# A change to a kernel

A Trainium2 kernel in raw Bass. Each change is traced through the code before it is run; then its result is given, and at the end why.

## The kernel

This version passes the check below.

~~~python
from contextlib import ExitStack
import concourse.bass as bass
from concourse import mybir
F32 = mybir.dt.float32
I32 = mybir.dt.int32
ALU = mybir.AluOpType
ACT = mybir.ActivationFunctionType
AXIS_X = mybir.AxisListType.X
P = 128
Q = 32
GATHER_FIRST = 22
Z_SLOTS = 5
ZP_SLOTS = 3
WARM_L0, WARM_FIRST_X = 7, 5
NAT, SWP = 0, 1
def cin_tower(nc, dense_t, ids, tables, w0, w1, w2, wt1, bt1, wt2, bt2, wt3, out):
    DENSE, B = dense_t.shape
    M, H, K = w0.shape
    D = tables[0].shape[1]
    TILES = B // P
    HALVES = 2
    ND = D // HALVES
    N = ND * P
    NH = N // 2
    ROW = D * P
    CH = M // 4
    PAIRS = CH // 2
    CH0 = (M // 2) * M // P
    PAIRS0 = CH0 // 2
    EXTRA = P // (M // 2)
    NE = N // EXTRA
    F1 = wt1.shape[1]
    F2 = wt2.shape[1]
    JC1, JC2 = F1 // P, F2 // P
    GRP = M * D // P
    HG, HM, HALF = GRP // 2, M // 2, GRP // 2 * P
    BLOCKS = TILES * HALVES
    LAST = BLOCKS - 1
    assert M == 32 and K == 64 and HALVES == 2
    def pool_l1(b):
        return (3,) if b == 0 else (0, 1)
    def pool_l2(b):
        return (3,)
    def gathers(b):
        return (4, 1, 19) if b == 0 else (12, 2, 4) if b == 1 else (12, 2, 2)
    def l1_phases(b):
        return (NAT, SWP) if b == 0 else (SWP, NAT)
    def l1_dve(b):
        return [(v, j) for v in l1_phases(b) for j in range(PAIRS) if not (v == NAT and j in pool_l1(b))]
    def l2_dve(b):
        return [(v, j) for v in (NAT, SWP) for j in range(PAIRS) if not (v == NAT and j in pool_l2(b))]
    def l1_order(b):
        if b == 0:
            return [(NAT, 0), (NAT, 1), (NAT, 2), (SWP, 0), (SWP, 1), (SWP, 2), (NAT, 3), (SWP, 3)]
        return [(NAT, 0), (NAT, 1), (SWP, 0), (SWP, 1), (SWP, 2), (SWP, 3), (NAT, 2), (NAT, 3)]
    def l2_order(b):
        return [(NAT, 0), (NAT, 1), (NAT, 2), (SWP, 0), (NAT, 3), (SWP, 1), (SWP, 2), (SWP, 3)]
    z_before = {}
    count = 0
    for i in range(PAIRS0):
        z_before[0, 0, i] = count
        count += 1
    for b in range(BLOCKS):
        for v, j in l1_dve(b):
            z_before[1, b, v, j] = count
            count += 1
        if b < LAST:
            for i in range(PAIRS0):
                z_before[0, b + 1, i] = count
                count += 1
        for v, j in l2_dve(b):
            z_before[2, b, v, j] = count
            count += 1
    zp_before = {}
    count = 0
    for b in range(BLOCKS):
        for l, pairs in ((1, pool_l1(b)), (2, pool_l2(b))):
            for j in pairs:
                zp_before[l, b, j] = count
                count += 1
    def l1_phase_end(b, v):
        return max(z_before[1, b, w, j] for w, j in l1_dve(b) if w == v) + 1
    def l0_end(b):
        return z_before[0, b, PAIRS0 - 1] + 1
    def l2_phase_end(b, v):
        return max(z_before[2, b, w, j] for w, j in l2_dve(b) if w == v) + 1
    def zp_end(l, b):
        return zp_before[l, b, (pool_l1(b) if l == 1 else pool_l2(b))[-1]] + 1
    PER_TILE = z_before[2, 5, NAT, 0] - z_before[2, 3, NAT, 0]
    ZP_PER_TILE = zp_before[1, 4, 0] - zp_before[1, 2, 0]
    assert PER_TILE % Z_SLOTS == 0 and ZP_PER_TILE % ZP_SLOTS == 0
    def blk(t, k):
        return 2 * t + k if isinstance(t, int) else 2 + k
    def since(t, per_tile):
        return 0 if isinstance(t, int) else per_tile * (t - 1)
    def is_last(t, k):
        return isinstance(t, int) and 2 * t + k == LAST
    with ExitStack() as ctx:
        def sb(name, shape, dt=F32):
            return ctx.enter_context(nc.sbuf_tensor(name, shape, dt))
        def ps(name, shape):
            return ctx.enter_context(nc.psum_tensor(name, shape, F32))
        def sem(name):
            return ctx.enter_context(nc.semaphore(name))
        x0t = nc.dram_tensor("x0t", [TILES * 2 * M, ROW], F32, kind="Internal")
        w0h = nc.dram_tensor("w0h", [M * 2 * H, K], F32, kind="Internal")
        w0m = nc.dram_tensor("w0m", [2 * M * H, K], F32, kind="Internal")
        x0b = [sb(f"x0b_{s}", [P, CH, N]) for s in range(HALVES)]
        x0_rep = sb("x0_rep", [P, N])
        x0_rot = sb("x0_rot", [P, CH0, N])
        x0_lo = sb("x0_lo", [P, NE])
        x0_hi = sb("x0_hi", [P, NE])
        z_dve = sb("z_dve", [P, Z_SLOTS, 2, N])
        z_pool = sb("z_pool", [P, ZP_SLOTS, 2, N])
        z_extra = sb("z_extra", [P, NE])
        xs = sb("xs", [P, N])
        zrelu = [sb(f"zrelu{l}", [P, NH]) for l in range(3)]
        zacc = [sb(f"zacc{l}", [P, NH]) for l in range(3)]
        zsum = [sb("zsum01", [2 * K, P]), sb("zsum2_dense", [K + DENSE, P])]
        sel = sb("sel", [P, K])
        w_sym = sb("w_sym", [P, CH0, K])
        w_symb = z_pool[:, 0, 0, 0:CH0 * K].rearrange("p (c k) -> p c k", k=K)
        diag_scale = sb("diag_scale", [P, 1])
        extra_mask = sb("extra_mask", [P, EXTRA])
        w_ex = sb("w_ex", [P, K])
        w_exb = sb("w_exb", [P, K])
        w_extra = sb("w_extra", [P, EXTRA, K])
        w_cin = [sb(f"w_cin{i}", [P, 2, CH, K]) for i in range(2)]
        wt1_rows = [2 * K, K + DENSE]
        wt1_in = [z_pool[0:wt1_rows[i], 1, i, 0:F1] for i in range(2)]
        wt2_in = z_pool[:, 2, 0, 0:JC1 * F2].rearrange("p (c j) -> p c j", j=F2)
        wt1_s = [sb(f"wt1_{i}", [wt1_rows[i], JC1, P]) for i in range(2)]
        wt2_s = sb("wt2_s", [P, JC1, JC2, P])
        wt3_s = sb("wt3_s", [P, JC2])
        bt1_s = sb("bt1_s", [P, JC1])
        bt2_s = sb("bt2_s", [P, JC2])
        ids_all = sb("ids_all", [P, TILES, M], I32)
        emb = sb("emb", [P, M * D])
        emb_t = sb("emb_t", [P, GRP, P])
        ident = sb("ident", [P, P])
        h1 = sb("h1", [P, JC1, P])
        h2 = sb("h2", [P, JC2, P])
        y_row = sb("y_row", [1, P])
        acc = [ps(f"acc{i}", [P, NH]) for i in range(3)]
        xq = [ps(f"xq{i}", [P, N]) for i in range(2)]
        psm = ps("psm", [P, 512])
        ids_in = sem("ids_in")
        dense_in = sem("dense_in")
        w0_copied = sem("w0_copied")
        w0_in = sem("w0_in")
        w1_in = sem("w1_in")
        w2_in = sem("w2_in")
        mlp_in = sem("mlp_in")
        mlp_ordered = sem("mlp_ordered")
        x0b_in = [[sem(f"x0b_in_{s}_{half}") for half in range(2)] for s in range(HALVES)]
        rep_in = sem("rep_in")
        rot_in = [sem(f"rot_in_{i}") for i in range(PAIRS0)]
        ext_in = sem("ext_in")
        x0t0_written = [sem(f"x0t0_written_{g}") for g in range(GRP)]
        x0t_written = sem("x0t_written")
        out_written = sem("out_written")
        ident_zeroed = sem("ident_zeroed")
        ident_ready = sem("ident_ready")
        gathered0 = [sem(f"gathered0_{g}") for g in range(GRP)]
        gathered = [sem(f"gathered_half{i}") for i in range(2)]
        emb_transposed = sem("emb_transposed")
        emb0_copied = sem("emb0_copied")
        emb_copied = sem("emb_copied")
        mask_ready = sem("mask_ready")
        w_summed = sem("w_summed")
        w_ready = sem("w_ready")
        z_made = sem("z_made")
        z_used = sem("z_used")
        zp_made = sem("zp_made")
        zp_used = sem("zp_used")
        ze_made = sem("ze_made")
        ze_used = sem("ze_used")
        x1_ready = [sem("x1_nat_ready"), sem("x1_swp_ready")]
        x2_ready = [sem("x2_nat_ready"), sem("x2_swp_ready")]
        rep_ready = sem("rep_ready")
        xs_x1_ready = sem("xs_x1_ready")
        xs_x2_ready = sem("xs_x2_ready")
        zacc_set = [sem(f"zacc{l}_set") for l in range(3)]
        zacc_added = [sem(f"zacc{l}_added") for l in range(3)]
        z_summed = sem("z_summed")
        zsum_ready = sem("zsum_ready")
        h1_done = sem("h1_done")
        h1_relu = sem("h1_relu")
        h2_done = sem("h2_done")
        h2_relu = sem("h2_relu")
        y_done = sem("y_done")
        y_copied = sem("y_copied")
        def x0b_ready(t, s, j):
            first = 2 * 4 * 16 if s == 0 else 4 * 16
            return x0b_in[s][j // 2], 4 * 16 * t + first
        def bank(k, i):
            return xq[(k + i) % 2]
        def l1_made(t, k, v):
            return z_made, l1_phase_end(blk(t, k), v) + since(t, PER_TILE)
        def l0_made(t, k):
            return z_made, l0_end(blk(t, k)) + since(t, PER_TILE)
        def l2_made(t, k, v):
            return z_made, l2_phase_end(blk(t, k), v) + since(t, PER_TILE)
        def pool_made(l, t, k):
            return zp_made, zp_end(l, blk(t, k)) + since(t, ZP_PER_TILE)
        def acc_done(l, t, k):
            if l == 0:
                return ze_used, 2 * t + k + 1
            b = blk(t, k)
            if l == 1:
                v, j = l1_order(b)[-1]
                return z_used, z_before[1, b, v, j] + 1 + since(t, PER_TILE)
            return z_used, l2_phase_end(b, SWP) + since(t, PER_TILE)
        block = ctx.enter_context(nc.Block())
        @block.sync
        def _(sp):
            def x0_rows(t, s, row, dims):
                return bass.AP(x0t, t * (2 * M * ROW) + (row * ROW + s * N), dims)
            def load_x0b(t, s, c0, c1):
                for r in range(4):
                    sp.dma_start(x0b[s][Q * r:Q * r + Q, c0:c1, :],
                                 x0_rows(t, s, r + 4 * c0, [[0, Q], [4 * ROW, c1 - c0], [1, N]])
                                 ).then_inc(x0b_in[s][c0 // (CH // 2)], 16)
            def load_l0(t, s):
                sp.dma_start(x0_rep[:, :], x0_rows(t, s, 0, [[ROW, M], [0, 4], [1, N]])).then_inc(rep_in, 16)
                for c in range(CH0):
                    sp.dma_start(x0_rot[:, c, :], x0_rows(t, s, c, [[ROW, M], [CH0 * ROW, 4], [1, N]])
                                 ).then_inc(rot_in[c // 2], 16)
                sp.dma_start(x0_lo[:, :],
                             x0_rows(t, s, 0, [[ROW, M // 2], [NE, EXTRA], [1, NE]])).then_inc(ext_in, 16)
                sp.dma_start(x0_hi[:, :],
                             x0_rows(t, s, M // 2, [[ROW, M // 2], [NE, EXTRA], [1, NE]])).then_inc(ext_in, 16)
            def load_dense(t):
                sp.dma_start(zsum[1][K:K + DENSE, :],
                             bass.AP(dense_t.tensor, t * P, [[B, DENSE], [1, P]])).then_inc(dense_in, 16)
            def body(t):
                first_tile, last_tile = isinstance(t, int) and t == 0, isinstance(t, int) and t == TILES - 1
                for k in range(2):
                    if not is_last(t, k):
                        if not (first_tile and k == 0):
                            sp.wait_ge(*l2_made(t, k - 1, SWP))
                            sp.wait_ge(*pool_made(2, t, k - 1))
                        for half in range(2):
                            load_x0b(t + k, 1 - k, CH // 2 * half, CH // 2 * (half + 1))
                    if first_tile and k == 0:
                        sp.wait_ge(*l0_made(0, 0))
                        sp.wait_ge(ze_made, 1)
                        load_l0(0, 1)
                    if not last_tile:
                        if k == 0:
                            sp.wait_ge(x0t_written, 64 * (t + 1))
                        sp.wait_ge(*l0_made(t, k + 1))
                        sp.wait_ge(ze_made, 2 * t + k + 2)
                        load_l0(t + 1, k)
                if not first_tile:
                    sp.wait_ge(h1_done, t)
                    load_dense(t)
            sp.dma_start(ids_all[:, :, :], ids.rearrange("(t p) f -> p t f", p=P)).then_inc(ids_in, 16)
            for l, (w, w_in) in enumerate(((w1, w1_in), (w2, w2_in))):
                for v in (NAT, SWP):
                    for r in range(4):
                        sp.dma_start(w_cin[l][Q * r:Q * r + Q, v, :, :],
                                     bass.AP(w.tensor, r * K * K + (r + v) % 2 * Q * K,
                                             [[K, Q], [4 * K * K, CH], [1, K]])).then_inc(w_in, 16)
            load_dense(0)
            for g in range(GRP):
                sp.wait_ge(x0t0_written[g], 32)
                if g == GRP - 1:
                    load_l0(0, 0)
                load_x0b(0, 0, 2 * g, 2 * g + 2)
            body(0)
            for t in range(1, TILES):
                body(t)
            sp.wait_ge(out_written, 16 * TILES)
        @block.gpsimd
        def _(pool):
            def gather(t, f, done):
                nc.gpsimd.indirect_dma_start(
                    out=emb[:, D * f:D * f + D], out_offset=None, in_=tables[f],
                    in_offset=bass.IndirectOffsetOnAxis(ap=ids_all[:, t, f:f + 1], axis=0)).then_inc(done, 16)
            def gather_later(i0, i1):
                for i in range(i0, min(i1, (TILES - 1) * M)):
                    t, f = 1 + i // M, i % M
                    if f % HM == 0:
                        pool.wait_ge(emb_transposed, GRP * (t - 1) + HG * (f // HM + 1))
                    gather(t, f, gathered[f // HM])
            def multiply(l, b, j):
                pool.wait_ge(*x0b_ready(b // 2, b % 2, j))
                n = zp_before[l, b, j]
                if n >= ZP_SLOTS:
                    pool.wait_ge(zp_used, n + 1 - ZP_SLOTS)
                nc.gpsimd.tensor_tensor(z_pool[:, n % ZP_SLOTS, :, :], x0b[b % 2][:, 2 * j:2 * j + 2, :],
                                        xs[:, :].unsqueeze(1).broadcast_to([P, 2, N]), ALU.mult).then_inc(zp_made, 1)
            def extra(b):
                pool.wait_ge(ext_in, 32 * (b + 1))
                if b > 0:
                    pool.wait_ge(ze_used, b)
                nc.gpsimd.tensor_tensor(z_extra[:, :], x0_lo[:, :], x0_hi[:, :], ALU.mult).then_inc(ze_made, 1)
            nc.gpsimd.memset(ident[:, :], 0.0).then_inc(ident_zeroed, 1)
            pool.wait_ge(ident_zeroed, 1)
            nc.gpsimd.affine_select(out=ident[:, :], in_=ident[:, :], compare_op=ALU.not_equal, fill=1.0, base=0,
                                    pattern=[[-1, P]], channel_multiplier=1).then_inc(ident_ready, 1)
            pool.wait_ge(ids_in, 16)
            for f in range(M):
                gather(0, f, gathered0[f // (M // GRP)])
            gather_later(0, GATHER_FIRST - 6)
            extra(0)
            gather_later(GATHER_FIRST - 6, GATHER_FIRST)
            pool.wait_ge(w_summed, 2)
            pool.wait_ge(mlp_ordered, 3)
            g = GATHER_FIRST
            for b in range(BLOCKS):
                n1, n2, n3 = gathers(b)
                pool.wait_ge(xs_x1_ready, b + 1)
                for j in pool_l1(b):
                    multiply(1, b, j)
                gather_later(g, g + n1)
                if b < LAST:
                    extra(b + 1)
                gather_later(g + n1, g + n1 + n2)
                pool.wait_ge(xs_x2_ready, b + 1)
                for j in pool_l2(b):
                    multiply(2, b, j)
                gather_later(g + n1 + n2, g + n1 + n2 + n3)
                g += n1 + n2 + n3
        @block.vector
        def _(dve):
            def product(base, t, in0, in1):
                if not isinstance(t, int) or base >= Z_SLOTS:
                    dve.wait_ge(z_used, base + 1 - Z_SLOTS + since(t, PER_TILE))
                nc.vector.tensor_tensor(z_dve[:, base % Z_SLOTS, :, :], in0.unsqueeze(1).broadcast_to([P, 2, N]), in1,
                                        ALU.mult).then_inc(z_made, 1)
            def cin_pair(l, t, k, v, j, i):
                dve.wait_ge(*x0b_ready(t, k, j))
                dve.wait_ge((x1_ready if l == 1 else x2_ready)[v], 2 * t + k + 1)
                product(z_before[l, blk(t, k), v, j], t, bank(k, i)[:, :], x0b[k][:, 2 * j:2 * j + 2, :])
            def layer0(t, k, in0):
                for i in range(PAIRS0):
                    dve.wait_ge(rot_in[i], 32 * (2 * t + k + 1))
                    product(z_before[0, blk(t, k), i], t, in0, x0_rot[:, 2 * i:2 * i + 2, :])
            def add_relu(l, t):
                dve.wait_ge(*acc_done(l, t, 1))
                dve.wait_ge(zacc_set[l], t + 1)
                if l == 0:
                    dve.wait_ge(xs_x1_ready, 2 * t + 2)
                    dve.wait_ge(x1_ready[NAT], 2 * t + 2)
                    dve.wait_ge(x1_ready[SWP], 2 * t + 2)
                    if not (isinstance(t, int) and t == 0):
                        dve.wait_ge(z_summed, t)
                if l == 1:
                    dve.wait_ge(xs_x2_ready, 2 * t + 2)
                    dve.wait_ge(x2_ready[NAT], 2 * t + 2)
                    dve.wait_ge(x2_ready[SWP], 2 * t + 2)
                nc.vector.scalar_tensor_tensor(zacc[l][:, :], acc[l][:, :], 0.0, zrelu[l][:, :], ALU.max,
                                               ALU.add).then_inc(zacc_added[l], 1)
            def body(t):
                first_tile = isinstance(t, int) and t == 0
                for k in range(2):
                    for i, (v, j) in enumerate(l1_dve(blk(t, k))):
                        cin_pair(1, t, k, v, j, l1_phases(blk(t, k)).index(v))
                        if k == 0 and i == 1 and first_tile is False:
                            dve.wait_ge(z_used, l2_phase_end(blk(t, -1), SWP) + since(t, PER_TILE))
                            dve.wait_ge(zacc_set[2], t)
                            nc.vector.scalar_tensor_tensor(zacc[2][:, :], acc[2][:, :], 0.0, zrelu[2][:, :], ALU.max,
                                                           ALU.add).then_inc(zacc_added[2], 1)
                        if k == 1 and i == 4:
                            add_relu(0, t)
                    if not is_last(t, k):
                        dve.wait_ge(rep_ready, 2 * t + k + 1)
                        layer0(t, k + 1, bank(k, 2)[:, :])
                    for i, (v, j) in enumerate(l2_dve(blk(t, k))):
                        cin_pair(2, t, k, v, j, 3 + v)
                        if k == 1 and i == 4:
                            add_relu(1, t)
            dve.wait_ge(ident_ready, 1)
            nc.vector.tensor_reduce(diag_scale[:, :], ident[:, :].rearrange("p (m q) -> p m q", q=4)[:, :, 0],
                                    AXIS_X, ALU.add).then_inc(mask_ready, 1)
            nc.vector.tensor_reduce(extra_mask[:, :], ident[:, :].rearrange("p (m e) -> p e m", e=EXTRA),
                                    AXIS_X, ALU.add).then_inc(mask_ready, 1)
            nc.vector.tensor_tensor(sel[:, :], ident[:, 0:K], ident[:, K:2 * K], ALU.add).then_inc(mask_ready, 1)
            dve.wait_ge(mask_ready, 3)
            nc.vector.tensor_scalar(diag_scale[:, :], diag_scale[:, :], -0.5, 1.0, ALU.mult, ALU.add).then_inc(mask_ready, 1)
            dve.wait_ge(w0_in, (3 + CH0) * 16)
            nc.vector.tensor_tensor(w_ex[:, :], w_ex[:, :], w_exb[:, :], ALU.add).then_inc(w_summed, 1)
            nc.vector.tensor_tensor(w_sym[:, :, :], w_sym[:, :, :], w_symb[:, :, :], ALU.add).then_inc(w_summed, 1)
            dve.wait_ge(w_summed, 2)
            dve.wait_ge(mask_ready, 4)
            nc.vector.tensor_scalar(w_sym[:, 0, :], w_sym[:, 0, :], diag_scale[:, 0:1], None, ALU.mult).then_inc(w_ready, 1)
            nc.vector.tensor_tensor(w_extra[:, :, :], w_ex[:, :].unsqueeze(1).broadcast_to([P, EXTRA, K]),
                                    extra_mask[:, :].unsqueeze(2).broadcast_to([P, EXTRA, K]),
                                    ALU.mult).then_inc(w_ready, 1)
            dve.wait_ge(rep_in, 16)
            layer0(0, 0, x0_rep[:, :])
            body(0)
            with dve.Fori(1, TILES - 2) as t:
                body(t)
            body(TILES - 2)
            body(TILES - 1)
            add_relu(2, TILES - 1)
        @block.scalar
        def _(act):
            def spread_nat(out_tile, l, ready):
                for half in range(2):
                    for side in range(2):
                        ins = nc.scalar.activation(out_tile[K * half:K * half + K, NH * side:NH * side + NH],
                                                   acc[l][K * side:K * side + K, :], ACT.Relu)
                ins.then_inc(ready, 1)
            def spread_swp(out_tile, l, ready):
                for r in range(4):
                    for side in range(2):
                        row = K * side + (r + 1) % 2 * Q
                        ins = nc.scalar.activation(out_tile[Q * r:Q * r + Q, NH * side:NH * side + NH],
                                                   acc[l][row:row + Q, :], ACT.Relu)
                ins.then_inc(ready, 1)
            def x1_nat(t, k):
                act.wait_ge(*acc_done(0, t, k))
                if blk(t, k) > 0:
                    act.wait_ge(*l2_made(t, k - 1, SWP))
                spread_nat(bank(k, l1_phases(blk(t, k)).index(NAT)), 0, x1_ready[NAT])
            def x1_swp(t, k):
                act.wait_ge(*acc_done(0, t, k))
                if blk(t, k) > 0:
                    act.wait_ge(*l2_made(t, k - 1, NAT))
                spread_swp(bank(k, l1_phases(blk(t, k)).index(SWP)), 0, x1_ready[SWP])
            def x1_pool(t, k):
                act.wait_ge(*acc_done(0, t, k))
                if blk(t, k) > 0:
                    act.wait_ge(*pool_made(2, t, k - 1))
                spread_nat(xs, 0, xs_x1_ready)
            def x2_nat(t, k):
                act.wait_ge(*acc_done(1, t, k))
                act.wait_ge(*l1_made(t, k, l1_phases(blk(t, k))[1]))
                spread_nat(bank(k, 3), 1, x2_ready[NAT])
            def x2_pool(t, k):
                act.wait_ge(*acc_done(1, t, k))
                act.wait_ge(*pool_made(1, t, k))
                spread_nat(xs, 1, xs_x2_ready)
            def x2_swp(t, k):
                act.wait_ge(*acc_done(1, t, k))
                if not is_last(t, k):
                    act.wait_ge(*l0_made(t, k + 1))
                spread_swp(bank(k, 4), 1, x2_ready[SWP])
            def rep(t, k):
                act.wait_ge(rep_in, 16 * (2 * t + k + 1))
                act.wait_ge(*l1_made(t, k - 1, l1_phases(blk(t, k - 1))[0]))
                for side in range(2):
                    ins = nc.scalar.copy(bank(k - 1, 2)[:, NH * side:NH * side + NH],
                                         x0_rep[:, NH * side:NH * side + NH])
                ins.then_inc(rep_ready, 1)
            def set_relu(l, t, k):
                act.wait_ge(*acc_done(l, t, k))
                nc.scalar.activation(zrelu[l][:, :], acc[l][:, :], ACT.Relu).then_inc(zacc_set[l], 1)
            def write_x0t(t, g0, g1, written):
                for rep_ in range(2):
                    act.dma_start(bass.AP(x0t, t * (2 * M * ROW) + (rep_ * M * ROW + g0 * P * P),
                                          [[P, P], [P * P, g1 - g0], [1, P]]),
                                  emb_t[:, g0:g1, :]).then_inc(written, 16)
            def move_first_tile(g0, g1):
                for g in range(g0, g1):
                    act.wait_ge(emb_transposed, g + 1)
                    ins = nc.scalar.copy(emb_t[:, g, :], psm[:, P * g:P * g + P])
                    ins.then_inc(emb0_copied, 1)
                    act.wait_ge(emb0_copied, g + 1)
                    write_x0t(0, g, g + 1, x0t0_written[g])
            def move_half(t, h):
                if h == 0:
                    if isinstance(t, int) and t == 1:
                        for g in range(GRP):
                            act.wait_ge(x0t0_written[g], 32)
                    else:
                        act.wait_ge(x0t_written, 64 * (t - 1))
                act.wait_ge(emb_transposed, GRP * t + HG * (h + 1))
                nc.scalar.copy(emb_t[:, HG * h:HG * h + HG, :],
                               psm[:, HALF:2 * HALF].rearrange("p (g b) -> p g b", g=HG)).then_inc(emb_copied, 1)
                act.wait_ge(emb_copied, 2 * (t - 1) + h + 1)
                write_x0t(t, HG * h, HG * h + HG, x0t_written)
            def zsum_out(t):
                act.wait_ge(z_summed, t + 1)
                nc.scalar.copy(zsum[0][:, :], psm[:, 0:P])
                nc.scalar.copy(zsum[1][0:K, :], psm[0:K, P:2 * P]).then_inc(zsum_ready, 1)
            def h1_out(t):
                act.wait_ge(h1_done, t + 1)
                for jc in range(JC1):
                    nc.scalar.activation(h1[:, jc, :], psm[:, P * jc:P * jc + P], ACT.Relu,
                                         bias=bt1_s[:, jc:jc + 1]).then_inc(h1_relu, 1)
            def h2_out(t):
                act.wait_ge(h2_done, t + 1)
                for jc in range(JC2):
                    ins = nc.scalar.activation(h2[:, jc, :], psm[:, P * jc:P * jc + P], ACT.Relu,
                                               bias=bt2_s[:, jc:jc + 1])
                ins.then_inc(h2_relu, 1)
            def y_out(t):
                act.wait_ge(y_done, t + 1)
                if not (isinstance(t, int) and t == 0):
                    act.wait_ge(out_written, 16 * t)
                nc.scalar.copy(y_row[0:1, :], psm[0:1, 0:P]).then_inc(y_copied, 1)
                act.wait_ge(y_copied, t + 1)
                act.dma_start(bass.AP(out.tensor, t * P, [[P, 1], [1, P]]), y_row[0:1, :]).then_inc(out_written, 16)
            def body(t):
                first_tile, last_tile = isinstance(t, int) and t == 0, isinstance(t, int) and t == TILES - 1
                more = not isinstance(t, int) or t + 2 < TILES
                for k in range(2):
                    last = is_last(t, k)
                    if k == 0 and first_tile:
                        move_half(1, 0)
                    elif k == 0 and not last_tile:
                        move_half(t + 1, 1)
                    x2_nat(t, k)
                    x2_pool(t, k)
                    x2_swp(t, k)
                    if not last:
                        x1_pool(t, k + 1)
                    if k == 0:
                        if not first_tile:
                            zsum_out(t - 1)
                        set_relu(1, t, 0)
                    elif not first_tile:
                        h2_out(t - 1)
                    if not last:
                        x1_swp(t, k + 1)
                        if k == 1:
                            set_relu(0, t, 2)
                    if k == 0 and first_tile:
                        move_half(1, 1)
                    if k == 1 and more:
                        move_half(t + 2, 0)
                    if k == 1 and not first_tile:
                        y_out(t - 1)
                    if not last:
                        x1_nat(t, k + 1)
                    if k == 0:
                        set_relu(2, t, 0)
                        if not first_tile:
                            h1_out(t - 1)
                    if not last_tile:
                        rep(t, k + 2)
            for rep0 in range(2):
                act.dma_start(bass.AP(w0h, rep0 * H * K, [[2 * H * K, M], [1, H * K]]),
                              w0.rearrange("m h k -> m (h k)")).then_inc(w0_copied, 16)
                act.dma_start(bass.AP(w0m, rep0 * M * H * K, [[H * K, M], [1, H * K]]),
                              w0.rearrange("m h k -> m (h k)")).then_inc(w0_copied, 16)
            act.wait_ge(w0_copied, 64)
            act.dma_start(w_ex[:, :], bass.AP(w0h, (M // 2) * K,
                                              [[(2 * H + 1) * K, M // 2], [0, EXTRA], [1, K]])).then_inc(w0_in, 16)
            act.dma_start(w_exb[:, :], bass.AP(w0m, (M // 2) * H * K,
                                               [[(H + 1) * K, M // 2], [0, EXTRA], [1, K]])).then_inc(w0_in, 16)
            act.dma_start(w_sym[:, :, :],
                          bass.AP(w0h, 0, [[(2 * H + 1) * K, M], [CH0 * K, 4], [1, CH0 * K]])).then_inc(w0_in, 16)
            for c in range(CH0):
                act.dma_start(w_symb[:, c, :],
                              bass.AP(w0m, c * H * K, [[(H + 1) * K, M], [CH0 * H * K, 4], [1, K]])).then_inc(w0_in, 16)
            act.dma_start(wt1_in[0], wt1[0:2 * K, :]).then_inc(mlp_in, 16)
            act.dma_start(wt1_in[1], wt1[2 * K:3 * K + DENSE, :]).then_inc(mlp_in, 16)
            act.dma_start(wt2_in, wt2.rearrange("(p c) j -> p c j", p=P)).then_inc(mlp_in, 16)
            act.dma_start(wt3_s[:, :], wt3.rearrange("(p c) o -> p (c o)", p=P)).then_inc(mlp_in, 16)
            act.dma_start(bt1_s[:, :], bt1.rearrange("(p c) -> p c", p=P)).then_inc(mlp_in, 16)
            act.dma_start(bt2_s[:, :], bt2.rearrange("(p c) -> p c", p=P)).then_inc(mlp_in, 16)
            move_first_tile(0, 1)
            act.wait_ge(mlp_in, 6 * 16)
            for i in range(2):
                nc.scalar.copy(wt1_s[i][:, :, :],
                               wt1_in[i].rearrange("p (f c) -> p c f", c=JC1)).then_inc(mlp_ordered, 1)
            nc.scalar.copy(wt2_s[:, :, :, :],
                           wt2_in.rearrange("p c (f j) -> p c j f", j=JC2)).then_inc(mlp_ordered, 1)
            move_first_tile(1, GRP)
            x1_nat(0, 0)
            x1_swp(0, 0)
            x1_pool(0, 0)
            set_relu(0, 0, 0)
            rep(0, 1)
            body(0)
            with act.Fori(1, TILES - 2) as t:
                body(t)
            body(TILES - 2)
            body(TILES - 1)
            zsum_out(TILES - 1)
            h1_out(TILES - 1)
            h2_out(TILES - 1)
            y_out(TILES - 1)
        @block.tensor
        def _(pe):
            def claim(l, t, k):
                if blk(t, k) == 0:
                    return
                if l == 0:
                    pe.wait_ge(xs_x1_ready, 2 * t + k)
                    pe.wait_ge(x1_ready[NAT], 2 * t + k)
                    pe.wait_ge(x1_ready[SWP], 2 * t + k)
                if l == 1:
                    pe.wait_ge(xs_x2_ready, 2 * t + k)
                    pe.wait_ge(x2_ready[NAT], 2 * t + k)
                    pe.wait_ge(x2_ready[SWP], 2 * t + k)
                if k == 1:
                    pe.wait_ge(zacc_set[l], t + 1)
                else:
                    pe.wait_ge(zacc_added[l], t + k // 2)
            def pair(l, z, weights, start, stop):
                for c in range(2):
                    for side in range(2):
                        ins = nc.tensor.matmul(acc[l][K * side:K * side + K, :], weights[c],
                                               z[:, c, NH * side:NH * side + NH],
                                               start=start and c == 0, stop=stop and c == 1)
                return ins
            def layer0(t, k):
                claim(0, t, k)
                for i in range(PAIRS0):
                    n = z_before[0, blk(t, k), i]
                    pe.wait_ge(z_made, n + 1 + since(t, PER_TILE))
                    pair(0, z_dve[:, n % Z_SLOTS, :, :], [w_sym[:, 2 * i + c, :] for c in range(2)],
                         i == 0, False).then_inc(z_used, 1)
                pe.wait_ge(ze_made, 2 * t + k + 1)
                for e in range(EXTRA // 2):
                    for side in range(2):
                        ins = nc.tensor.matmul(acc[0][K * side:K * side + K, NE * e:NE * e + NE],
                                               w_extra[:, EXTRA // 2 * side + e, :], z_extra[:, :],
                                               start=False, stop=e == EXTRA // 2 - 1)
                ins.then_inc(ze_used, 1)
            def cin_pair(l, t, k, v, j, i):
                weights = [w_cin[l - 1][:, v, 2 * j + c, :] for c in range(2)]
                b = blk(t, k)
                if v == NAT and j in (pool_l1(b) if l == 1 else pool_l2(b)):
                    n = zp_before[l, b, j]
                    pe.wait_ge(zp_made, n + 1 + since(t, ZP_PER_TILE))
                    pair(l, z_pool[:, n % ZP_SLOTS, :, :], weights, i == 0, i == 2 * PAIRS - 1).then_inc(zp_used, 1)
                else:
                    n = z_before[l, b, v, j]
                    pe.wait_ge(z_made, n + 1 + since(t, PER_TILE))
                    pair(l, z_dve[:, n % Z_SLOTS, :, :], weights, i == 0, i == 2 * PAIRS - 1).then_inc(z_used, 1)
            def transpose_first():
                for g in range(GRP):
                    pe.wait_ge(gathered0[g], 16 * M // GRP)
                    if g > 0:
                        pe.wait_ge(emb0_copied, g)
                    nc.tensor.transpose(psm[:, P * g:P * g + P], emb[:, P * g:P * g + P],
                                        ident[:, :]).then_inc(emb_transposed, 1)
            def transpose_half(t, h):
                pe.wait_ge(gathered[h], 16 * HM * t)
                for g in range(HG):
                    c = P * (HG * h + g)
                    nc.tensor.transpose(psm[:, HALF + P * g:HALF + P * g + P], emb[:, c:c + P],
                                        ident[:, :]).then_inc(emb_transposed, 1)
            def sum_d(t):
                for l in range(3):
                    pe.wait_ge(zacc_added[l], t + 1)
                last = ND // 2 - 1
                for d in range(ND // 2):
                    for l in range(2):
                        nc.tensor.matmul(psm[K * l:K * l + K, 0:P], sel[:, :], zacc[l][:, P * d:P * d + P],
                                         start=d == 0, stop=d == last)
                for d in range(ND // 2):
                    ins = nc.tensor.matmul(psm[0:K, P:2 * P], sel[:, :], zacc[2][:, P * d:P * d + P],
                                           start=d == 0, stop=d == last)
                ins.then_inc(z_summed, 1)
            def mlp1(t):
                pe.wait_ge(zsum_ready, t + 1)
                pe.wait_ge(dense_in, 16 * (t + 1))
                for jc in range(JC1):
                    for i in range(2):
                        ins = nc.tensor.matmul(psm[:, P * jc:P * jc + P], wt1_s[i][:, jc, :], zsum[i][:, :],
                                               start=i == 0, stop=i == 1)
                ins.then_inc(h1_done, 1)
            def mlp2(t):
                pe.wait_ge(h1_relu, JC1 * (t + 1))
                for jc in range(JC2):
                    for c in range(JC1):
                        ins = nc.tensor.matmul(psm[:, P * jc:P * jc + P], wt2_s[:, c, jc, :],
                                               h1[:, c, :], start=c == 0, stop=c == JC1 - 1)
                ins.then_inc(h2_done, 1)
            def mlp3(t):
                pe.wait_ge(h2_relu, t + 1)
                for c in range(JC2):
                    ins = nc.tensor.matmul(psm[0:1, 0:P], wt3_s[:, c:c + 1], h2[:, c, :],
                                           start=c == 0, stop=c == JC2 - 1)
                ins.then_inc(y_done, 1)
            def keep_warm(n):
                for _i in range(n):
                    nc.tensor.matmul(psm[:, :], ident[:, :], emb_t[:, :, :].rearrange("p g b -> p (g b)"),
                                     start=True, stop=True)
            def body(t):
                first_tile, last_tile = isinstance(t, int) and t == 0, isinstance(t, int) and t == TILES - 1
                more = not isinstance(t, int) or t + 2 < TILES
                for k in range(2):
                    claim(1, t, k)
                    for i, (v, j) in enumerate(l1_order(blk(t, k))):
                        cin_pair(1, t, k, v, j, i)
                        if k == 0 and i == 2:
                            if first_tile:
                                pe.wait_ge(emb0_copied, GRP)
                                transpose_half(1, 0)
                            elif not last_tile:
                                transpose_half(t + 1, 1)
                    if not is_last(t, k):
                        layer0(t, k + 1)
                    if not first_tile:
                        if k == 0:
                            if not last_tile:
                                pe.wait_ge(emb_copied, 2 * (t + 1))
                            sum_d(t - 1)
                        else:
                            mlp2(t - 1)
                    claim(2, t, k)
                    for i, (v, j) in enumerate(l2_order(blk(t, k))):
                        cin_pair(2, t, k, v, j, i)
                        if i == 2 and k == 0 and first_tile:
                            pe.wait_ge(emb_copied, 1)
                            transpose_half(1, 1)
                        if i == 2 and k == 1 and more:
                            if first_tile:
                                pe.wait_ge(emb_copied, 2)
                            else:
                                pe.wait_ge(h2_relu, t)
                            transpose_half(t + 2, 0)
                        if i == 6 and k == 1 and not first_tile:
                            if more:
                                pe.wait_ge(emb_copied, 2 * (t + 1) + 1)
                            mlp3(t - 1)
                    if not first_tile:
                        if k == 0:
                            mlp1(t - 1)
                        else:
                            pe.wait_ge(y_copied, t)
                    elif k == 1:
                        pe.wait_ge(emb_copied, 3)
            pe.wait_ge(ident_ready, 1)
            transpose_first()
            pe.wait_ge(emb0_copied, GRP)
            pe.wait_ge(x0t0_written[GRP - 1], 32)
            keep_warm(WARM_L0)
            pe.wait_ge(w_ready, 2)
            layer0(0, 0)
            keep_warm(WARM_FIRST_X)
            pe.wait_ge(w1_in, 8 * 16)
            pe.wait_ge(w2_in, 8 * 16)
            pe.wait_ge(mlp_in, 6 * 16)
            pe.wait_ge(mlp_ordered, 3)
            body(0)
            with pe.Fori(1, TILES - 2) as t:
                body(t)
            body(TILES - 2)
            body(TILES - 1)
            sum_d(TILES - 1)
            mlp1(TILES - 1)
            mlp2(TILES - 1)
            mlp3(TILES - 1)
N_TABLES = 32
def kernel(**inputs):
    import numpy as _np
    import concourse.bacc as _bacc
    from concourse import mybir as _mybir
    from concourse.bass_utils import run_bass_kernel_spmd as _run
    nc = _bacc.Bacc("TRN2", target_bir_lowering=False, num_devices=1)
    arrays = {}
    def dram(name, transposed=False):
        a = _np.ascontiguousarray(_np.asarray(inputs[name]).T if transposed else inputs[name])
        arrays[f"in_{name}_dram"] = a
        return nc.dram_tensor(f"in_{name}_dram", a.shape, _mybir.dt.from_np(a.dtype), kind="ExternalInput").ap()
    tables = [dram(f"tbl_{f}") for f in range(N_TABLES)]
    out = nc.dram_tensor("out_0_dram", (inputs["ids"].shape[0], 1), F32, kind="ExternalOutput").ap()
    cin_tower(nc, dram("dense_ctx", transposed=True), dram("ids"), tables, dram("L0_rec_W0"), dram("L0_rec_W1"), dram("L0_rec_W2"),
              dram("W_top1"), dram("b_top1"), dram("W_top2"), dram("b_top2"), dram("W_top3"), out)
    r = _run(nc, [arrays], core_ids=[0])
    return r.results[0]["out_0_dram"]
~~~

## The check

Each version is built for the chip and then run in the instruction-level simulator with its race detector on. The run must end, and the outputs must be finite and agree with the reference within bounds. A version can fail by a data race, a semaphore race, a deadlock, NaN or inf, wrong values, a read of memory that it has not written, or a refusal by the build. The simulator fills memory that was never written with NaN and refuses most reads of bytes that still belong to an earlier tile. The race detector takes semaphore waits and drains, with what follows from them, as order. Queue order serves between TensorE's matmuls and transposes, except in the row-tile case below; on another engine it does not order a compute instruction's write after an earlier compute instruction's read, whatever the distance. It also counts as data races, when nothing orders them, two engines on one PSUM bank and 32-partition quadrant, reads included; two matmuls from different row tiles of one tiling mode into one bank and quadrant; and two Pool instructions in which different Q7 cores both read or both write the same 16 partitions, the cores being counted from each operand's start partition. A wait on an engine's compute instruction covers its earlier compute instructions. Most reads of SBUF or PSUM bytes last written under another tensor's name are refused, padding included.

## Change 1, to the kernel above

~~~diff
--- before.py
+++ after.py
@@ -121,10 +121,10 @@
         w_sym = sb("w_sym", [P, CH0, K])
         w_symb = z_pool[:, 0, 0, 0:CH0 * K].rearrange("p (c k) -> p c k", k=K)
         diag_scale = sb("diag_scale", [P, 1])
-        extra_mask = sb("extra_mask", [P, EXTRA])
+        extra_mask = sb("extra_mask", [P, 2])
         w_ex = sb("w_ex", [P, K])
         w_exb = sb("w_exb", [P, K])
-        w_extra = sb("w_extra", [P, EXTRA, K])
+        w_extra = sb("w_extra", [P, 2, K])
         w_cin = [sb(f"w_cin{i}", [P, 2, CH, K]) for i in range(2)]
         wt1_rows = [2 * K, K + DENSE]
         wt1_in = [z_pool[0:wt1_rows[i], 1, i, 0:F1] for i in range(2)]
@@ -227,9 +227,9 @@
                     sp.dma_start(x0_rot[:, c, :], x0_rows(t, s, c, [[ROW, M], [CH0 * ROW, 4], [1, N]])
                                  ).then_inc(rot_in[c // 2], 16)
                 sp.dma_start(x0_lo[:, :],
-                             x0_rows(t, s, 0, [[ROW, M // 2], [NE, EXTRA], [1, NE]])).then_inc(ext_in, 16)
+                             x0_rows(t, s, 0, [[NE, EXTRA], [ROW, M // 2], [1, NE]])).then_inc(ext_in, 16)
                 sp.dma_start(x0_hi[:, :],
-                             x0_rows(t, s, M // 2, [[ROW, M // 2], [NE, EXTRA], [1, NE]])).then_inc(ext_in, 16)
+                             x0_rows(t, s, M // 2, [[NE, EXTRA], [ROW, M // 2], [1, NE]])).then_inc(ext_in, 16)
             def load_dense(t):
                 sp.dma_start(zsum[1][K:K + DENSE, :],
                              bass.AP(dense_t.tensor, t * P, [[B, DENSE], [1, P]])).then_inc(dense_in, 16)
@@ -375,8 +375,8 @@
             dve.wait_ge(ident_ready, 1)
             nc.vector.tensor_reduce(diag_scale[:, :], ident[:, :].rearrange("p (m q) -> p m q", q=4)[:, :, 0],
                                     AXIS_X, ALU.add).then_inc(mask_ready, 1)
-            nc.vector.tensor_reduce(extra_mask[:, :], ident[:, :].rearrange("p (m e) -> p e m", e=EXTRA),
-                                    AXIS_X, ALU.add).then_inc(mask_ready, 1)
+            nc.vector.tensor_reduce(extra_mask[:, :], ident[:, :].rearrange("p (q a m) -> p a q m", a=2, m=M // 2),
+                                    mybir.AxisListType.XY, ALU.add).then_inc(mask_ready, 1)
             nc.vector.tensor_tensor(sel[:, :], ident[:, 0:K], ident[:, K:2 * K], ALU.add).then_inc(mask_ready, 1)
             dve.wait_ge(mask_ready, 3)
             nc.vector.tensor_scalar(diag_scale[:, :], diag_scale[:, :], -0.5, 1.0, ALU.mult, ALU.add).then_inc(mask_ready, 1)
@@ -386,8 +386,8 @@
             dve.wait_ge(w_summed, 2)
             dve.wait_ge(mask_ready, 4)
             nc.vector.tensor_scalar(w_sym[:, 0, :], w_sym[:, 0, :], diag_scale[:, 0:1], None, ALU.mult).then_inc(w_ready, 1)
-            nc.vector.tensor_tensor(w_extra[:, :, :], w_ex[:, :].unsqueeze(1).broadcast_to([P, EXTRA, K]),
-                                    extra_mask[:, :].unsqueeze(2).broadcast_to([P, EXTRA, K]),
+            nc.vector.tensor_tensor(w_extra[:, :, :], w_ex[:, :].unsqueeze(1).broadcast_to([P, 2, K]),
+                                    extra_mask[:, :].unsqueeze(2).broadcast_to([P, 2, K]),
                                     ALU.mult).then_inc(w_ready, 1)
             dve.wait_ge(rep_in, 16)
             layer0(0, 0, x0_rep[:, :])
@@ -541,9 +541,9 @@
                               w0.rearrange("m h k -> m (h k)")).then_inc(w0_copied, 16)
             act.wait_ge(w0_copied, 64)
             act.dma_start(w_ex[:, :], bass.AP(w0h, (M // 2) * K,
-                                              [[(2 * H + 1) * K, M // 2], [0, EXTRA], [1, K]])).then_inc(w0_in, 16)
+                                              [[0, EXTRA], [(2 * H + 1) * K, M // 2], [1, K]])).then_inc(w0_in, 16)
             act.dma_start(w_exb[:, :], bass.AP(w0m, (M // 2) * H * K,
-                                               [[(H + 1) * K, M // 2], [0, EXTRA], [1, K]])).then_inc(w0_in, 16)
+                                               [[0, EXTRA], [(H + 1) * K, M // 2], [1, K]])).then_inc(w0_in, 16)
             act.dma_start(w_sym[:, :, :],
                           bass.AP(w0h, 0, [[(2 * H + 1) * K, M], [CH0 * K, 4], [1, CH0 * K]])).then_inc(w0_in, 16)
             for c in range(CH0):
@@ -609,11 +609,12 @@
                     pair(0, z_dve[:, n % Z_SLOTS, :, :], [w_sym[:, 2 * i + c, :] for c in range(2)],
                          i == 0, False).then_inc(z_used, 1)
                 pe.wait_ge(ze_made, 2 * t + k + 1)
-                for e in range(EXTRA // 2):
-                    for side in range(2):
+                for a in range(2):
+                    for q in range(4):
+                        side, e = q // 2, 2 * (q % 2) + a
                         ins = nc.tensor.matmul(acc[0][K * side:K * side + K, NE * e:NE * e + NE],
-                                               w_extra[:, EXTRA // 2 * side + e, :], z_extra[:, :],
-                                               start=False, stop=e == EXTRA // 2 - 1)
+                                               w_extra[Q * q:Q * q + Q, a, :], z_extra[Q * q:Q * q + Q, :],
+                                               start=False, stop=a == 1 and q % 2 == 1)
                 ins.then_inc(ze_used, 1)
             def cin_pair(l, t, k, v, j, i):
                 weights = [w_cin[l - 1][:, v, 2 * j + c, :] for c in range(2)]
~~~

### Trace

1. The diff, hunk by hunk.
   - `extra_mask` becomes `[P, 2]` and `w_extra` becomes `[P, 2, K]` (SBUF; both shrink).
   - `load_l0`: the `x0_lo` and `x0_hi` sources now go chunk outermost, row next. Semaphore `ext_in` keeps its two increments of 16.
   - The vector reduce that builds `extra_mask` takes a `p a q m` view of `ident` and axis XY. It still increments `mask_ready`.
   - The `w_extra` product broadcasts over 2 instead of `EXTRA`. It increments `w_ready`.
   - The `w_ex` and `w_exb` loads put the stride-0 dim outermost. They increment `w0_in`.
   - Tensor `layer0`: the extra term becomes eight matmuls on 32-partition slices of `w_extra` and `z_extra`, into the `acc[0]` bank, with new flags.

2. Constants. `acc` is `[P, NH]` in fp32 and each `pair` matmul writes NH columns, at most 512. Three `acc`, two `xq` of N columns and `psm` of 512 fill eight banks when N = 1024 and NH = 512. So ND = 8, D = 16 and ROW = 2048. With M = 32: EXTRA = 128 / 16 = 8, NE = 128, CH0 = 4, PAIRS0 = 2, GRP = 4. The `acc[0]` tensor is exactly one 2 KiB bank over four quadrants.

3. Data layout of `x0_lo` and `x0_hi`. The dims `[[NE, EXTRA], [ROW, M // 2], [1, NE]]` are 8 x 16 x 128, so partition p = 16e + m.
   - p = 0 holds row 0, columns 0..127.
   - p = 17 holds row 1, columns 128..255.
   - p = 127 holds row 15, columns 896..1023.
   - `x0_hi` holds rows 16 + m at the same chunk.

   The element count is 128 x 128 on both sides, as before. The Trainium skill's DMA page ties the engine count k to the slowest dim, here 8 instead of 16 on the source side; that costs speed, while the full increment of 16 still means everything has landed. `pool.wait_ge(ext_in, 32 * (b + 1))` therefore still covers both loads. The layout is consistent.

4. Do the weights follow the new partition order? `w_ex` reads `(M // 2) * K + (2H+1) * K * m`, which is row m, column 16 + m of `w0h`, repeated for each e outermost. `w_exb` reads row 16 + m, column m. Partition 17 gets m = 1 and partition 127 gets m = 15, which agrees with step 3. `dve.wait_ge(w0_in, (3 + CH0) * 16)` is 112, still seven loads: `w_ex`, `w_exb`, `w_sym` and four `w_symb`.

5. The mask. `ident` columns split as c = 32q + 16a + m with q = 4, and the view is `p a q m`. Reducing the last two dims leaves `extra_mask[p, a]` = 1 where (p // 16) % 2 == a.
   - p = 0: a = 0.
   - p = 17: a = 1.
   - p = 127: 127 // 16 = 7, so a = 1.

   The operand is a partition dim and three free dims, and the output `[P, 2]` has one value per a. `ident_ready` is awaited first. `mask_ready` still gets three increments, then a fourth from `diag_scale`, and `dve.wait_ge(mask_ready, 4)` precedes the product. `w_extra` is wholly written, 128 x 2 x 64, before `w_ready` reaches 2, and the tensor queue waits for that. No unwritten bytes are read.

6. Do the new matmuls compute the same sum? For q and a, `side, e = q // 2, 2 * (q % 2) + a`, so the global chunk is 4 * side + e = 2q + a.
   - a = 0, q = 0: partitions 0..31, chunk 0, `acc[0][0:64, 0:128]`. The mask keeps partitions 0..15, which hold chunk 0.
   - a = 0, q = 1: partitions 32..63, chunk 2, `acc[0][0:64, 256:384]`. The mask keeps partitions 32..47, which hold chunk 2.
   - a = 0, q = 3: partitions 96..127, chunk 6, `acc[0][64:128, 256:384]`.
   - a = 1, q = 3: chunk 7, `acc[0][64:128, 384:512]`.

   All eight chunks are hit once. `start=False` adds to columns that the preceding `pair` calls set. `stop` falls on the last matmul of each side: a = 1 with q = 1, and a = 1 with q = 3. The arithmetic is right.

7. Are the operands legal? Slices of 32 partitions start at 0, 32, 64 and 96, and outputs start at 0 and 64. The Trainium skill's TensorE page lists 0/32/64/96 as start partitions that choose row and column tiles. Both operands of each matmul start on the same partition. No refusal follows from these lines.

8. What orders these matmuls among themselves? Previously every extra matmul contracted all 128 partitions, one full-height row tile, and queue order sufficed. Now each q is its own row tile, of 32 rows by 64 columns. The sequence in trip a = 0 is:
   - q = 0: row tile 0, output partitions 0..63 (quadrants 0 and 1) of the `acc[0]` bank.
   - q = 1: row tile 32, output partitions 0..63, the same bank and the same quadrants.
   - q = 2 and q = 3: row tiles 64 and 96, both into quadrants 2 and 3.

   The only wait is `pe.wait_ge(ze_made, 2 * t + k + 1)`, ahead of the loop. Between q = 0 and q = 1 stands no wait, and the only increment is `ins.then_inc(ze_used, 1)` after the eighth.

9. Do disjoint columns save it? q = 0 writes columns 0..127 and q = 1 writes columns 256..383. The Trainium skill's PSUM page says that different row tiles may not access one PSUM bank at the same time, and that two TensorE writes from different row tiles of one mode into one bank and quadrant raise the collision error. That rule goes by bank and quadrant, not by address. The stated check counts the same thing: two matmuls from different row tiles of one tiling mode into one bank and quadrant. All eight have one shape, hence one mode. The suspicion stands.

10. Does in-order completion excuse it? The skill's TensorE page has matmuls start and complete in issue order, yet shows different row tiles overlapping, with starts about 4 ns apart. Start order therefore leaves both streams writing at once. The pairs (q 0, q 1) and (q 2, q 3) occur in every block, first in `layer0(0, 0)`.

11. The remaining places. `ze_used` is incremented on the last matmul and covers the earlier ones. `extra(b)` waits for `ze_used` at b, and `load_l0` waits for `ze_made`, so reuse of `z_extra`, `x0_lo` and `x0_hi` is unchanged. No semaphore count moved, so a deadlock has no source here.

12. Weighing. The numbers, masks, weights and counts agree, so wrong values are not expected from the arithmetic. The collision between row tiles 0 and 32 in the `acc[0]` bank is unordered on every schedule and is met in the first layer-0 block. The forecast is a data race of the PSUM-bank kind.

Verdict before the run: it fails with a data race (chance of passing: 6 in 100).

### Result

The version failed with a data race.

~~~text
PsumBankConflict: PSUM bank conflict (core 0): PE WRITE(acc0) and the earlier PE WRITE(acc0) both use PSUM bank 0, partitions 0-31, and nothing orders them: the earlier instruction is PE instruction #20 and engine PE is only synchronized with PE instructions through #4. PSUM collision: two Tensor Engine matmuls from different row tiles (stationary operands at SBUF partitions 0 and 32, tiling mode 32x64) write the same PSUM bank quadrant (partitions 0-63 and 0-63) without ordering. The PE array runs different row tiles of one tiling mode concurrently; on trn2 this is NRT error 1004 (PSUM_COLLISION) at 4 or more fp32 columns per matmul and silently wrong sums at 1-2 columns.
Prior Instruction I-2725 :  PE Matmult wait:S[ze_made]>=1 out=[dt.float32@acc0_set:[[512, 64], [1, 128]]] in=[dt.float32@z_extra_set:[[128, 32], [1, 128]], dt.float32@w_extra_set:[[128, 32], [1, 64]]] start_tensor_calc=False stop_tensor_calc=False tile_size=(32, 64) tile_position=(0, 0) 
Current Instruction I-2726 :  PE Matmult out=[dt.float32@acc0_set+256:[[512, 64], [1, 128]]] in=[dt.float32@z_extra_set+4096:[[128, 32], [1, 128]], dt.float32@w_extra_set+4096:[[128, 32], [1, 64]]] start_tensor_calc=False stop_tensor_calc=False tile_size=(32, 64) tile_position=(32, 0) 
~~~

## Trying a fix

Steps 8 and 9 found this fault. I-2725 is a = 0, q = 0 at tile_position (0, 0), I-2726 is q = 1 at (32, 0); both write `acc0` in partitions 0-63. Each side's two row tiles need one completion wait between them.

~~~diff
--- before.py
+++ after.py
@@ -176,4 +176,5 @@
         ze_made = sem("ze_made")
         ze_used = sem("ze_used")
+        ze_half = sem("ze_half")
         x1_ready = [sem("x1_nat_ready"), sem("x1_swp_ready")]
         x2_ready = [sem("x2_nat_ready"), sem("x2_swp_ready")]
@@ -610,10 +611,14 @@
                          i == 0, False).then_inc(z_used, 1)
                 pe.wait_ge(ze_made, 2 * t + k + 1)
-                for a in range(2):
-                    for q in range(4):
-                        side, e = q // 2, 2 * (q % 2) + a
-                        ins = nc.tensor.matmul(acc[0][K * side:K * side + K, NE * e:NE * e + NE],
-                                               w_extra[Q * q:Q * q + Q, a, :], z_extra[Q * q:Q * q + Q, :],
-                                               start=False, stop=a == 1 and q % 2 == 1)
+                for h in range(2):
+                    for a in range(2):
+                        for side in range(2):
+                            q, e = 2 * side + h, 2 * h + a
+                            ins = nc.tensor.matmul(acc[0][K * side:K * side + K, NE * e:NE * e + NE],
+                                                   w_extra[Q * q:Q * q + Q, a, :], z_extra[Q * q:Q * q + Q, :],
+                                                   start=False, stop=h == 1 and a == 1)
+                    if h == 0:
+                        ins.then_inc(ze_half, 1)
+                        pe.wait_ge(ze_half, 2 * t + k + 1)
                 ins.then_inc(ze_used, 1)
             def cin_pair(l, t, k, v, j, i):
~~~

Each half keeps one row tile per side: 0 and 64, then 32 and 96, on different quadrants. The wait on the fourth matmul orders the halves. `ze_half` rises once per block, so `2 * t + k + 1` is exact, and `claim` orders the next block. All eight chunks and the last `stop` per side remain. The remaining risk is a hidden fault, such as how row tile 64 is judged against the full-height `pair` matmuls before it. Chance of passing: 88 in 100.

The patched version passed the check.

The pass confirms that one completion wait between the halves removes the race, and that sums, masks and `ze_half` counts hold in the simulator; the patched version was not run on a chip. The patch cures the fault and keeps the whole layout change. It gives up any overlap between the halves: the wait also puts q = 0 before q = 3, which no shared quadrant needs. No other printed matmul slices its contraction this way.

## Why change 1 failed

The rule comes from the stated check, and the Trainium skill's PSUM page agrees: two matmuls from different row tiles of one tiling mode may not write one PSUM bank and quadrant at once, whatever their columns. Before the change each extra matmul contracted all 128 partitions, so there was a single row tile and queue order sufficed.

A chip would be harmed too: at 128 columns the PSUM page and the message give error 1004 (not run on a chip here).

The trace in hindsight. Step 8 decided it, and it holds: four row tiles and one wait ahead of the loop. Step 9 rightly refused the disjoint columns as an excuse, and step 10 rightly refused in-order completion. Step 2 inferred N = 1024 from filling eight banks, since D is not printed; the message's row steps, 512 for `acc0` and 128 for `z_extra`, confirm NH and NE. The first run stopped at the race, so it left the values of steps 3 to 6 untested; the patched version keeps those layouts, weights and masks, and its outputs agreed with the reference.

To carry over. When a change cuts a full-height matmul into slices of its contraction that fall in different row tiles of one tiling mode, of 32 rows or of 64, check whether two of them write one PSUM bank and quadrant without a wait for the earlier one's completion or an explicit drain between them; neither disjoint columns nor TensorE queue order makes that safe.
